# A change to a kernel

A Trainium2 kernel in raw Bass. Each change is traced through the code before it is run; then its result is given, and at the end why.

## The inputs

From the reference program:

~~~python
kernel_name = 'mk_vit_tower_postln_d1_tok_img256_r4_00bbb9'
~~~

The reference program's inputs, by name, type and shape:

~~~text
x: float32 [64, 64, 64, 1]
L0_tok_p_w: float32 [32, 3]
L0_tok_p_b: float32 [32]
L0_tok_fw: float32 [4, 2, 32, 32, 12, 12, 2]
L0_tok_w1_w: float32 [4, 32, 32]
L0_tok_w1_b: float32 [4, 32]
L0_tok_w2_w: float32 [4, 32, 32]
L0_tok_w2_b: float32 [4, 32]
L0_tok_q1_w: float32 [4, 32]
L0_tok_q1_b: float32 [4]
L0_tok_q2_w: float32 [1, 4]
L0_tok_q2_b: float32 [1]
L0_attn_Wq_comp: float32 [64, 64]
L0_attn_Wkv_comp: float32 [64, 64]
L0_attn_Wqc: float32 [64, 48]
L0_attn_Wqr: float32 [64, 16]
L0_attn_Wkc: float32 [64, 48]
L0_attn_Wkr: float32 [64, 16]
L0_attn_Wv: float32 [64, 64]
L0_ffn_router_w1: float32 [64, 32]
L0_ffn_router_b1: float32 [32]
L0_ffn_router_w2: float32 [32, 6]
L0_ffn_router_b2: float32 [6]
L0_ffn_expert_w1: float32 [6, 64, 64]
L0_ffn_expert_b1: float32 [6, 64]
L0_ffn_expert_w2: float32 [6, 64, 64]
L0_ffn_expert_b2: float32 [6, 64]
L0_ffn_expert_w3: float32 [6, 64, 64]
L0_ffn_expert_b3: float32 [6, 64]
~~~

## The kernel

This version passes the check below. Parts that the changes do not touch are left out, as marked.

~~~python
from contextlib import ExitStack
import numpy as np
import concourse.bass as bass
from concourse import mybir
F32 = mybir.dt.float32
ALU = mybir.AluOpType
ACT = mybir.ActivationFunctionType
AX = mybir.AxisListType
B, S, C, L, NQ = 64, 64, 32, 4, 4
NKX, NKY = 24, 12
BP = B // 2
OG = C // 4
K6 = NKY // 2
PM = K6 * 2 * NKX
D, E, HID, RH = 64, 6, 64, 32
HR = 16
NEG = -3.0e38
LAYOUT = [("ident", 128), ("row_inv", 128), ("col_inv", 256), ("col_fwd", 64), ("row_fwd", 224),
          ("one", 128), ("gx_part", 4), ("gy_row", 32), ("same", 16), ("rep", 128), ("pick_out", 128),
          ("gmodes", PM), ("quarter", 4), ("of_pair", BP),
          ("cos_q", 64), ("sin_q", 64), ("cos_k", 64), ("sin_k", 64), ("causal", 64), ("rank", 6)]
AT = {}
for _name, _width in LAYOUT:
    AT[_name] = (sum(w for n, w in LAYOUT[:len(AT)]), _width)
NCONST = sum(w for _, w in LAYOUT)
def constants():
    f = {n: np.zeros((128, w), np.float64) for n, w in LAYOUT}
    kx = np.array(list(range(12)) + list(range(-12, 0)))
    ky = np.arange(NKY)
    pos = np.arange(S)
    tx = 2 * np.pi * np.outer(kx, pos) / S
    ty = 2 * np.pi * np.outer(ky, pos) / S
    f["ident"][:] = np.eye(128)
    for b in range(2):
        f["row_inv"][b * 24:b * 24 + 24, b * 64:b * 64 + 64] = np.cos(tx) / 8
        f["row_inv"][48 + b * 24:72 + b * 24, b * 64:b * 64 + 64] = -np.sin(tx) / 8
    v = np.zeros((K6, 2, 2, 4, 2, 2, S))
    for k in range(NKY):
        w = (1.0 if k == 0 else 2.0) / 8
        for o in range(4):
            v[k % K6, k // K6, 0, o, o // 2, o % 2] = w * np.cos(ty[k])
            v[k % K6, k // K6, 1, o, o // 2, o % 2] = w * np.sin(ty[k])
    f["col_inv"][:96] = v.reshape(96, 256)
    c = np.zeros((2, S, 2, 2, NKY))
    order = [K6 * (m % 2) + m // 2 for m in range(NKY)]
    for o in range(2):
        c[o, :, o, 0] = np.cos(ty[order]).T / 8
        c[o, :, o, 1] = -np.sin(ty[order]).T / 8
    f["col_fwd"][:, :48] = c.reshape(128, 48)
    d = np.zeros((2, 128, 112))
    for b in range(2):
        r = slice(b * 64, b * 64 + 64)
        re, im = slice(b * 24, b * 24 + 24), slice(64 + b * 24, 88 + b * 24)
        d[0, r, re], d[0, r, im] = np.cos(tx).T / 8, -np.sin(tx).T / 8
        d[1, r, re], d[1, r, im] = np.sin(tx).T / 8, np.cos(tx).T / 8
    f["row_fwd"][:] = d.transpose(1, 0, 2).reshape(128, 224)
    grid = np.linspace(0.0, 1.0, S, dtype=np.float32)
    p = np.arange(128)
    f["one"][:] = 1
# ... lines 60 to 64 left out
    k_yh, k_x0 = p // 32 % 2, p % 2
    e = np.zeros((128, 2, 2, 2, 2))
    for v in range(2):
        e[p, v, v, k_yh, k_x0] = 1
    f["same"][:] = e.reshape(128, 16)
    r = np.zeros((C, 2, 2, 2, OG, 2))
    for ch in range(C):
        r[ch, ch % 2, :, ch // 2 % 2, ch // 4, :] = 1
    f["rep"][:C] = r.reshape(C, 128)
    fields = np.stack([np.tile(grid[:, None], (1, S)), np.tile(grid[None], (S, 1)), np.ones((S, S))])
    m = np.fft.fft2(fields.astype(np.float64))[:, kx][:, :, ky] / S
# ... lines 76 to 82 left out
    f["of_pair"][:] = (p[:, None] % 32) == np.arange(32)
    g = np.zeros((128, 2, 2, 32))
    for xl in range(2):
        g[p, yh, xl, 8 * xt + 4 * xv + 2 * xl + x0] = 1
    f["pick_out"][:] = g.reshape(128, 128)
    half = HR // 2
    theta = (1.0 / (np.float32(10000.0) ** (np.arange(half, dtype=np.float32) / np.float32(half)))).astype(np.float32)
    ang = (pos.astype(np.float32)[:, None] * theta[None]).astype(np.float32)
    cos, sin = np.ones((64, S)), np.zeros((64, S))
    for i in range(half):
        for s in range(2):
            cos[48 + 2 * i + s] = np.cos(ang[:, i])
            sin[48 + 2 * i + s] = (-1, 1)[s] * np.sin(ang[:, i])
    for n, m in (("cos", cos), ("sin", sin)):
        f[n + "_k"][:] = np.tile(m, (2, 1))
        f[n + "_q"][:] = np.tile(m, (2, 1)) / np.sqrt(D)
    f["causal"][:] = np.where(np.arange(64)[None] > (p % 64)[:, None], NEG, 0)
    f["rank"][:] = np.arange(E, 0, -1)
    return np.concatenate([f[n] for n, _ in LAYOUT], 1).astype(np.float32)
SMALL = [("px", 32), ("q1T", 4), ("w2n", L * 32), ("comps", 8), ("q1b", 1), ("q2", 1), ("q2b", 1),
         ("b1", L * 2), ("w2b", L), ("WqcT", 64), ("WkvcT", 64), ("Wq", 64), ("Wqs", 64),
         ("Wk", 64), ("Wks", 64), ("Wv", 64), ("rw1", 32), ("rw2", 6), ("rb1", 1), ("rb2", 6),
         ("eb1", 3), ("eb2", 3), ("eb3", 384)]
SAT = {}
for _name, _width in SMALL:
    SAT[_name] = (sum(w for n, w in SMALL[:len(SAT)]), _width)
NSMALL = sum(w for _, w in SMALL)
def program(nc, x, fw, w12, pT, small, ew, const, out):
    with ExitStack() as ctx:
        def sb(name, *shape):
            return ctx.enter_context(nc.sbuf_tensor(name, [128, *shape], F32))
        def sem(name):
            return ctx.enter_context(nc.semaphore(name))
        ps = ctx.enter_context(nc.psum_tensor("ps", [128, 8, 512], F32))
        cs = sb("cs", NCONST)
        sm = sb("sm", NSMALL)
        def K(name):
            a, w = AT[name]
            return cs[:, a:a + w]
        def W(name):
            a, w = SAT[name]
            return sm[:, a:a + w]
        H = sb("H", BP, K6, 2, NKX)
        Z = sb("Z", K6, NKX, BP, 2)
        G = sb("G", BP, 2, 4, 32)
        fws = sb("fws", K6 * NKX, 2, C)
        w1c = sb("w1c", 2, 128)
        w2c = sb("w2c", 128)
        pbd = sb("pbd", 128)
        dc = sb("dc", 2, K6, 2, NKX)
        qs_all = sb("qs_all", L, 2, 8, NQ)
        qs = sb("qs", 2, 8, NQ)
        Z1 = sb("Z1", K6, 2, 2, NKX)
        Zt = sb("Zt", OG, K6 * 2 * 2, 4)
        V = sb("V", OG, 128)
        R = sb("R", 2, 32, 2, OG, 2)
        RT = sb("RT", 2, 2, 4, 2, 64)
        US = sb("US", OG, 128)
        U = sb("U", 2 * NKY, C)
        XS = sb("XS", NKY, 2, C)
        XT = sb("XT", PM)
        q1w2 = U[0:32, 0, 0:L * NQ]
        comp = sb("comp", 12)
        gxp = sb("gxp", 4)
        S0 = sb("S0", 4, 32)
        XN = R[:].rearrange("p a b c d e -> p (a b c d e)")
        XNT = RT[:].rearrange("p a b c d e -> p (a b c d e)")
        HC = Z1[:].rearrange("p a b c d -> p (a b c d)")[:, 0:PM]
        PSEL = Z[:].rearrange("p a b c d -> p (a b c d)")[:, 0:BP * 128]
        load_s = sem("load_s")
        load_fw = sem("load_fw")
        load_w12 = sem("load_w12")
        load_p = sem("load_p")
        load_x = sem("load_x")
        load_xg = sem("load_xg")
        wr_zero = sem("wr_zero")
        w_neg = sem("w_neg")
        w1_neg = sem("w1_neg")
# ... lines 161 to 166 left out
        g_init = sem("g_init")
        mix_pe = sem("mix_pe")
        z_act = sem("z_act"); z_dve = sem("z_dve")
        dc_ready = sem("dc_ready")
        h_whole = sem("h_whole")
        pe_w1 = sem("pe_w1"); pe_t = sem("pe_t"); pe_a = sem("pe_a"); pe_b = sem("pe_b")
        pe_c = sem("pe_c"); pe_tu = sem("pe_tu"); pe_d = sem("pe_d")
        pe_t2 = sem("pe_t2"); pe_w2 = sem("pe_w2"); pe_g = sem("pe_g")
        z1_re = sem("z1_re"); z1_im = sem("z1_im"); zt_0 = sem("zt_0"); zt_1 = sem("zt_1")
        v_ready = sem("v_ready")
        r_ready = sem("r_ready"); us_ready = sem("us_ready"); rt_ready = sem("rt_ready"); u_ready = sem("u_ready")
        x_re = sem("x_re"); x_im = sem("x_im"); xt_ready = sem("xt_ready"); h_add = sem("h_add"); g_add = sem("g_add")
        stored = sem("stored")
        waited = sem("waited")
        tail_load = sem("tail_load")
        def r_part(h, q):
            return R[:].rearrange("p i g h o x -> p h o (i g) x")[:, h, 4 * q:4 * q + 4]
        def zt_copy(copy, half):
            src = ps[0:96, 4 + half, 0:384].rearrange("p (a g o) -> p g a o", g=OG, o=4)
            return copy(Zt[0:96, :, 12 * half:12 * half + 12, :], src)
        def xs_copy(copy, ri):
            return copy(XS[0:48, :, ri, :], ps[64 * ri:64 * ri + 48, 6, 0:384].rearrange("p (a c) -> p a c", c=C))
        block = ctx.enter_context(nc.Block())
        xg = x.rearrange("b (h t l z) (u y) o -> u z h l t b (y o)", h=2, t=8, l=2, u=2)
        Zf = Z[:].rearrange("p a b c d -> p (a b c d)")
        Hf = H[:].rearrange("p a b c d -> p (a b c d)")
        Ff = fws[:].rearrange("p a b c -> p (a b c)")
        NT = 16 * 128
        TOK, XTT, QT, KT = [Zf[:, NT * i:NT * i + NT] for i in range(4)]
        VT, PR, PT, Y1 = [Hf[:, NT * i:NT * i + NT] for i in range(4)]
        N1, N1T, T0, T1 = [Ff[:, NT * i:NT * i + NT] for i in range(4)]
        RHS = QT
        H1 = [KT[:, 512 * i:512 * i + 512] for i in range(3)]
        H2 = [VT[:, 512 * i:512 * i + 512] for i in range(3)]
        GP = PR[:, 0:1536]
        fo = sb("fo", 2, 2, 32)
        wb = sb("wb", 5, 128)
        wr1 = sb("wr1", 64)
        wr2 = sb("wr2", 2, E)
        ew1 = R[:].rearrange("p a b c d e -> p (a b c d e)")[:, 0:384]
        ew2 = R[:].rearrange("p a b c d e -> p (a b c d e)")[:, 384:768]
        ew3 = R[:].rearrange("p a b c d e -> p (a b c d e)")[:, 768:1152]
        st = sb("st", 4, 32)
        gt = sb("gt", 6, 32, E)
        gm = sb("gm", 6, 32)
        names = ["t_load", "w_ps", "w_rdy", "relu_a", "relu_d", "fo_rdy", "h_ps", "h_sb", "xt_ps", "xt_sb",
                 "qk_ps", "qk_mul", "qk_sb", "v_ps", "v_sb", "s_ps", "s_sh", "p_exp", "p_sb", "pt_ps", "pt_sb", "o_ps",
                 "ln_c", "ln_sq", "ln_v", "ln_std", "n1_sb", "nt_ps", "nt_sb", "rh_ps", "rh_sb", "lg_ps",
                 "lg_sh", "lg_exp", "g_dif", "g_exp", "gate", "l1_ps", "l1_sb", "l2_ps", "l2_sb", "l3_ps", "l3_rd", "y_sb"]
        T = {n: sem("t_" + n) for n in names}
        @block.sync
        def _(sp):
            sp.dma_start(XN.rearrange("p (b y) -> p b y", y=S), x.rearrange("(b i) x y o -> (i x) b (y o)", i=2)).then_inc(load_x, 16)
            sp.dma_start(cs[:], const).then_inc(load_s, 16)
            sp.dma_start(sm[:], small).then_inc(load_s, 16)
            sp.wait_ge(wr_zero, 1)
            for b in range(4):
                sp.dma_start(pbd[3 * b:3 * b + 3, 32 * b:32 * b + 32], pT).then_inc(load_p, 16)
            def layer_w12(l):
                for kyp in range(2):
                    for ri in range(2):
                        r = 64 * kyp + 32 * ri
                        sp.dma_start(w1c[r:r + 32, 0, r:r + 32], w12[bass.ds(l, 1), 0, :, :].rearrange("a i o -> (a i) o")).then_inc(load_w12, 16)
                        q = 64 * kyp + 32 * (1 - ri)
                        sp.dma_start(w1c[r:r + 32, 1, q:q + 32], w12[bass.ds(l, 1), 0, :, :].rearrange("a i o -> (a i) o")).then_inc(load_w12, 16)
                        sp.dma_start(w2c[r:r + 32, r:r + 32], w12[bass.ds(l, 1), 1, :, :].rearrange("a i o -> (a i) o")).then_inc(load_w12, 16)
            sp.dma_start(fws[:].rearrange("p a b c -> p (a b c)"), fw[0]).then_inc(load_fw, 16)
            layer_w12(0)
            with sp.Fori(0, L - 1) as l:
                sp.wait_ge(mix_pe, (l + 1) * 18)
                sp.dma_start(fws[:].rearrange("p a b c -> p (a b c)"), fw[bass.ds(l + 1, 1)].rearrange("a p n -> (a p) n")).then_inc(load_fw, 16)
                sp.wait_ge(pe_w2, (l + 1) * BP)
                layer_w12(l + 1)
            sp.wait_ge(mix_pe, L * 18)
            XG = fws[:].rearrange("p a b c -> p (a b c)")[:, 0:BP * 256].rearrange("p (b h l y) -> p h l b y", h=2, l=2, y=32)
            for q in range(NQ):
                for u in range(2):
                    for z in range(2):
                        for xh in range(2):
                            for xl in range(2):
                                r = 8 * u + 4 * z + q
                                sp.dma_start(XG[r:r + 113:16, xh, xl], xg[u, z, xh, xl]).then_inc(load_xg, 16)
            sp.wait_ge(pe_g, L * BP)
            sp.wait_ge(T["w_rdy"], 1)
            sp.dma_start(ew1, ew[:, 0:384]).then_inc(T["t_load"], 16)
            for e in range(E):
                r, q = slice(64 * (e % 2), 64 * (e % 2) + 64), 128 * (e // 2) + 64 * (e % 2)
                sp.dma_start(ew2[r, q:q + 64], ew[r, 384 + 64 * (e // 2):448 + 64 * (e // 2)]).then_inc(T["t_load"], 16)
                sp.dma_start(ew3[r, q:q + 64], ew[r, 576 + 64 * (e // 2):640 + 64 * (e // 2)]).then_inc(T["t_load"], 16)
            sp.wait_ge(T["y_sb"], 1)
            od = out.rearrange("(h p i) x d -> p i x h d", p=2, i=2)
            for p in range(2):
                for i in range(2):
                    sp.dma_start(od[p, i], N1[64 * p:64 * p + 64, :].rearrange("p (h i d) -> p i h d", i=2, d=D)[:, i]).then_inc(stored, 16)
            sp.wait_ge(stored, 64)
        @block.tensor
        def _(pe):
            mm = pe.matmul
            def own_wait():
                pe.sem_inc(waited, 1)
            pe.wait_ge(load_s, 32)
            for l in range(L):
                a = mm(ps[0:32, 0, 4 * l:4 * l + 4], W("w2n")[0:32, 32 * l:32 * l + 32], W("q1T")[0:32, :], start=True, stop=True)
            a.then_inc(setup_pe, 1)
            pe.wait_ge(setup_dve, 1)
            mm(ps[:, 1, 0:16], K("rep")[0:32, :], q1w2, start=True, stop=True)
            mm(ps[:, 2, 0:8], XT[0:32, 0:128], W("comps")[0:32, :], start=True, stop=True).then_inc(setup_pe, 1)
            pe.wait_ge(load_x, 16)
            pe.wait_ge(setup_dve, 2)
# ... lines 276 to 290 left out
            pe.wait_ge(load_p, 64)
            mm(ps[:, 4, 0:PM], pbd[0:12, :], K("gmodes")[0:12, :], start=True, stop=True).then_inc(hc_ps, 1)
            pe.wait_ge(e_dve, 4)
            for j in range(2):
# ... lines 295 to 299 left out
            xs = XS[0:48].rearrange("p (k a) b c -> p k (a b c)", a=2)
            for k in range(K6):
                a = pe.transpose(ps[:, 7, 48 * k:48 * k + 48], xs[:, k], K("ident")[0:48, 0:48])
            a.then_inc(e_pe, 1)
            pe.wait_ge(e_act, 5)
            pe.wait_ge(psel_ready, 1)
            for t in range(BP):
                if t >= 4:
                    pe.wait_ge(h0_sb, t - 3)
                mm(ps[:, t % 4, 0:PM], PSEL[:, 128 * t:128 * t + 128], XT[:, :], start=True, stop=True).then_inc(h0_ps, 1)
            def front(n, t):
                src = Z[:, :, :, bass.ds(t, 1), :]
                for ri in range(2):
                    a = mm(ps[:, 4 + ri, 0:PM], w1c[:, ri, :], src.rearrange("p k x a b -> p k (a b) x"), start=True, stop=True)
                a.then_inc(pe_w1, 1)
            def front_t(n):
                pe.wait_ge(z1_re, n + 1)
                pe.wait_ge(z1_im, n + 1)
                for k in range(K6):
                    a = pe.transpose(ps[0:96, 4 + k // 3, 128 * (k % 3):128 * (k % 3) + 128],
                                     Z1[:, k].rearrange("p a b c -> p (a b c)"), K("ident"))
                a.then_inc(pe_t, 1)
            def front_a(n):
                pe.wait_ge(zt_0, n + 1)
                pe.wait_ge(zt_1, n + 1)
                for og in range(OG):
                    a = mm(ps[0:96, 4 + og // 4, 128 * (og % 4):128 * (og % 4) + 128],
                           Zt[0:96, og].rearrange("p a b -> p (a b)"), K("row_inv")[0:96, :], start=True, stop=True)
                    if og % 4 == 3:
                        a.then_inc(pe_a, 1)
            def back1(n):
                pe.wait_ge(v_ready, 2 * n + 2)
                for q in range(2):
                    for h in range(2):
                        if q == 1 and h == 1:
                            pe.wait_ge(g_add, n + 1)
                        mm(ps[:, 2 * q + h, :], K("col_inv")[0:96, 128 * h:128 * h + 128],
                           V[0:96, 4 * q:4 * q + 4, :].rearrange("p a b -> p (a b)"), start=True, stop=True).then_inc(pe_b, 1)
            def back2(n):
                pe.wait_ge(h_add, n + 1)
                for q in range(2):
                    pe.wait_ge(r_ready, 4 * n + 2 * q + 2)
                    own_wait()
                    for h in range(2):
                        a = mm(ps[64 * h:64 * h + 64, 6 + q, :], K("col_fwd"),
                               r_part(h, q), start=True, stop=True)
                    a.then_inc(pe_c, 1)
            def back3(n):
                for q in range(2):
                    pe.wait_ge(us_ready, 2 * n + q + 1)
                    for og in range(4):
                        a = pe.transpose(ps[:, 6 + q, 128 * og:128 * og + 128], US[:, 4 * q + og, :], K("ident"))
                    a.then_inc(pe_tu, 1)
            def grow(n, v):
                if v == 0:
                    pe.wait_ge(rt_ready, 2 * n + 2)
                for xt in range(4):
                    a = mm(ps[32 * xt:32 * xt + 32, 3, 0:256], qs[:, v].rearrange("p a b -> p (a b)"),
                           RT[:, :, :, xt, v, :], start=(v == 0), stop=(v == 1))
                if v == 1:
                    a.then_inc(pe_g, 1)
            def back4(n):
                pe.wait_ge(u_ready, n + 1)
                for j in range(2):
                    a = mm(ps[0:112, 6, 0:384], K("row_fwd")[:, 112 * j:112 * j + 112],
                           U[:, NKY * j:NKY * j + NKY, :].rearrange("p a b -> p (a b)"), start=(j == 0), stop=(j == 1))
                a.then_inc(pe_d, 1)
# ... lines 367 to 370 left out
                xs = XS[0:48].rearrange("p (k a) b c -> p k (a b c)", a=2)
                for k in range(K6):
                    a = pe.transpose(ps[:, 7, 48 * k:48 * k + 48], xs[:, k], K("ident")[0:48, 0:48])
                a.then_inc(pe_t2, 1)
                grow(n, 1)
                pe.wait_ge(xt_ready, n + 1)
                mm(ps[:, 6, 0:PM], w2c[:, :], XT[:, :], start=True, stop=True).then_inc(pe_w2, 1)
            with pe.Fori(0, L) as l:
                pe.wait_ge(h_whole, l + 1)
                pe.wait_ge(load_fw, l * 16 + 16)
                pe.wait_ge(w_neg, l * 2 + 2)
                for m in range(18):
# ... lines 383 to 385 left out
                    for s in range(8):
                        k, kxi = divmod(8 * m + s, NKX)
                        for kyp in range(2):
                            r = slice(64 * kyp, 64 * kyp + 64)
                            a = mm(ps[r, m % 4, 64 * s:64 * s + 64], fws[r, 8 * m + s].rearrange("p a b -> p (a b)"),
                                   H[r, :, k, :, kxi], start=True, stop=True)
                    a.then_inc(mix_pe, 1)
                pe.wait_ge(z_act, l * 9 + 9)
                pe.wait_ge(z_dve, l * 9 + 9)
                pe.wait_ge(q_cur, l + 1)
                pe.wait_ge(load_w12, l * 192 + 192)
                pe.wait_ge(w1_neg, l * 2 + 2)
                front(l * BP, 0)
                front_t(l * BP)
                front_a(l * BP)
                with pe.Fori(0, BP - 1) as t:
                    n = l * BP + t
                    back1(n)
                    front(n + 1, t + 1)
                    back2(n)
# ... lines 406 to 415 left out
            for w, name in enumerate(("Wq", "Wqs", "Wk", "Wks", "Wv")):
                for i in range(2):
                    a = mm(ps[64 * i:64 * i + 64, 0, 64 * w:64 * w + 64], W("WqcT" if w < 2 else "WkvcT")[0:64, :], W(name)[0:64, :], start=True, stop=True)
            a.then_inc(T["w_ps"], 1)
            pe.wait_ge(T["fo_rdy"], 1)
            g6 = G[:].rearrange("p (h r) i (a b) y -> p h r i a b y", r=2, a=2)
            for j in range(4):
# ... lines 423 to 431 left out
                a.then_inc(T["h_ps"], 1)
            def turn(bank0, src, ready, done, free=None):
                for j in range(4):
                    if free is not None:
                        pe.wait_ge(*free)
                    pe.wait_ge(ready, j + 1)
                    for k in range(4):
                        c = 512 * j + 128 * k
                        a = pe.transpose(ps[:, bank0 + j, 128 * k:128 * k + 128], src[:, c:c + 128], K("ident"))
                    a.then_inc(done, 1)
# ... lines 442 to 444 left out
            for j in range(4):
                if j >= 2:
                    pe.wait_ge(T["qk_mul"], 4 * j - 4)
                for w in range(4):
                    mm(ps[:, 4 * (j % 2) + w, :], wb[:, w, :], XTT[:, 512 * j:512 * j + 512], start=True, stop=True).then_inc(T["qk_ps"], 1)
            for j in range(4):
                pe.wait_ge(T["qk_mul"], 9 + j)
# ... lines 452 to 481 left out
            for j in range(4):
                pe.wait_ge(T["nt_sb"], j + 1)
                mm(ps[0:64, 4 + j, :], wr1[:, :], N1T[:, 512 * j:512 * j + 512], start=True, stop=True).then_inc(T["rh_ps"], 1)
            pe.wait_ge(T["rh_sb"], 4)
            for g in range(16):
# ... lines 487 to 490 left out
            for n in range(8):
                i, j = n // 4, n % 4
                r = slice(64 * i, 64 * i + 64)
                for p in range(3):
                    m = 3 * n + p
                    if m >= 2:
                        pe.wait_ge(T["l1_sb"], m - 1)
                    mm(ps[:, m % 2, :], ew1[r, 128 * p:128 * p + 128], N1T[r, 512 * j:512 * j + 512], start=True, stop=True).then_inc(T["l1_ps"], 1)
                for p in range(3):
                    m = 3 * n + p
                    pe.wait_ge(T["l1_sb"], m + 1)
                    if m >= 2:
                        pe.wait_ge(T["l2_sb"], m - 1)
                    mm(ps[:, 2 + m % 2, :], ew2[:, 128 * p:128 * p + 128], H1[p], start=True, stop=True).then_inc(T["l2_ps"], 1)
                for p in range(3):
                    pe.wait_ge(T["l2_sb"], 3 * n + p + 1)
                    if n:
                        pe.wait_ge(T["l3_rd"], 3 * n - 2 + p)
                    mm(ps[:, 4 + p, :], K("one")[0:1, :], W("eb3")[0:1, 128 * p:128 * p + 128].unsqueeze(1).to_broadcast([1, 4, 128]),
                       start=True, stop=False, skip_group_check=True)
                    for k in range(4):
                        a = mm(ps[:, 4 + p, 128 * k:128 * k + 128], H2[p][:, 128 * k:128 * k + 128], ew3[:, 128 * p:128 * p + 128],
                               start=False, stop=True, skip_group_check=True)
                    a.then_inc(T["l3_ps"], 1)
        @block.scalar
        def _(act):
            cp = act.copy
            for j in range(2):
                act.wait_ge(e_pe, 2 * j + 1)
                cp(XNT[:, 1024 * j:1024 * j + 512], ps[:, 2 * j, :]).then_inc(e_act, 1)
            act.wait_ge(e_pe, 5)
            cp(US[:, 0:4, :].rearrange("p a b -> p (a b)"), ps[:, 4, :]).then_inc(e_act, 1)
            act.wait_ge(e_pe, 9)
            xs_copy(act.copy, 1).then_inc(e_act, 1)
            act.wait_ge(e_pe, 10)
            cp(XT[:, :], ps[:, 7, 0:PM]).then_inc(e_act, 1)
            def back_a(n):
                for q in range(2):
                    for h in range(2):
                        act.wait_ge(pe_b, 4 * n + 2 * q + h + 1)
                        act.activation(r_part(h, q), ps[:, 2 * q + h, :].rearrange("p (g a x) -> p g a x", g=4, x=2), ACT.Relu).then_inc(r_ready, 1)
            def back_b(n):
                for q in range(2):
                    act.wait_ge(pe_c, 2 * n + q + 1)
                    cp(US[:, 4 * q:4 * q + 4, :].rearrange("p a b -> p (a b)"), ps[:, 6 + q, :]).then_inc(us_ready, 1)
            def front_z(n):
                act.wait_ge(pe_t, n + 1)
                zt_copy(act.copy, 0).then_inc(zt_0, 1)
            def front_v(n):
                for q in range(2):
                    act.wait_ge(pe_a, 2 * n + q + 1)
                    cp(V[0:96, 4 * q:4 * q + 4, :].rearrange("p a b -> p (a b)"), ps[0:96, 4 + q, :]).then_inc(v_ready, 1)
            def back_c(n):
                act.wait_ge(pe_d, n + 1)
                xs_copy(act.copy, 1).then_inc(x_im, 1)
                act.wait_ge(pe_t2, n + 1)
                cp(XT[:, :], ps[:, 7, 0:PM]).then_inc(xt_ready, 1)
            with act.Fori(0, L) as l:
                for m in range(0, 18, 2):
                    act.wait_ge(mix_pe, l * 18 + m + 1)
                    cp(Z[:].rearrange("p a b c d -> p (a b c d)")[:, 512 * m:512 * m + 512], ps[:, m % 4, :]).then_inc(z_act, 1)
                front_z(l * BP)
                front_v(l * BP)
                with act.Fori(0, BP - 1) as t:
                    n = l * BP + t
                    back_a(n)
                    back_b(n)
                    front_z(n + 1)
                    front_v(n + 1)
                    back_c(n)
                n = l * BP + (BP - 1)
# ... lines 562 to 566 left out
            for j in range(4):
                c = slice(2048 * j, 2048 * j + 2048)
                act.wait_ge(T["relu_d"], j + 1)
                act.activation(gf[:, c], gf[:, c], ACT.Relu).then_inc(T["relu_a"], 1)
# ... lines 571 to 573 left out
            for j in range(4):
                act.wait_ge(T["xt_ps"], j + 1)
                cp(XTT[:, 512 * j:512 * j + 512], ps[:, j, :]).then_inc(T["xt_sb"], 1)
            for j in range(4):
                act.wait_ge(T["v_ps"], j + 1)
                cp(VT[:, 512 * j:512 * j + 512], ps[:, j, :]).then_inc(T["v_sb"], 1)
            for j in range(4):
                act.wait_ge(T["s_sh"], j + 1)
                c = slice(512 * j, 512 * j + 512)
                act.activation(PR[:, c], T0[:, c], ACT.Exp).then_inc(T["p_exp"], 1)
            for j in range(4):
                act.wait_ge(T["pt_ps"], j + 1)
                cp(PT[:, 512 * j:512 * j + 512], ps[:, j, :]).then_inc(T["pt_sb"], 1)
            def ln_act(k):
                act.wait_ge(T["ln_c"], k + 1)
                act.activation(T1, T0, ACT.Square).then_inc(T["ln_sq"], 1)
                act.wait_ge(T["ln_v"], k + 1)
                act.activation(st[:, 2, :], st[:, 1, :], ACT.Sqrt).then_inc(T["ln_std"], 1)
            ln_act(0)
            for j in range(4):
                act.wait_ge(T["nt_ps"], j + 1)
                cp(N1T[:, 512 * j:512 * j + 512], ps[:, j, :]).then_inc(T["nt_sb"], 1)
            for j in range(4):
                act.wait_ge(T["rh_ps"], j + 1)
                act.activation(RHS[0:64, 512 * j:512 * j + 512], ps[0:64, 4 + j, :], ACT.Relu, bias=W("rb1")[0:64, :]).then_inc(T["rh_sb"], 1)
            act.wait_ge(T["lg_sh"], 1)
            act.activation(gt[:, 1], gt[:, 0], ACT.Exp).then_inc(T["lg_exp"], 1)
            act.wait_ge(T["g_dif"], 1)
            act.activation(gm[:, 3], gm[:, 2], ACT.Exp).then_inc(T["g_exp"], 1)
# ... lines 603 to 611 left out
        def _(ve):
            chain = [0]
            step = sem("ve_step")
            def then(ins):
                chain[0] += 1
                ins.then_inc(step, 1)
                ve.wait_ge(step, chain[0])
            tt, ts, cp = ve.tensor_tensor, ve.tensor_scalar, ve.tensor_copy
            ve.wait_ge(load_s, 32)
            cp(XT[0:32, 0:128].rearrange("p (a q) -> p a q", q=4), W("q1T")[0:32, :].unsqueeze(1).to_broadcast([32, 32, 4]))
            ve.wait_ge(setup_pe, 1)
            cp(q1w2, ps[0:32, 0, 0:16]).then_inc(setup_dve, 1)
            ve.memset(dc[:], 0.0)
            ve.wait_ge(setup_pe, 2)
            for l in range(L):
                tt(qs_all[:, l].rearrange("p v m q -> p (v m) q"), ps[:, 1, 4 * l:4 * l + 4].unsqueeze(1).to_broadcast([128, 16, 4]),
                   K("same").unsqueeze(2).to_broadcast([128, 16, 4]), ALU.mult)
            then(cp(comp[:, 0:8], ps[:, 2, 0:8]))
            then(ve.reduce_sum(comp[:, 8:9], comp[:, 3:8], AX.X))
            then(tt(comp[:, 9:10], comp[:, 8:9], W("q1b"), ALU.add))
            then(ts(gxp[:, :], K("gx_part"), comp[:, 1:2], comp[:, 9:10], ALU.mult, ALU.add))
            for xr in range(4):
                a = ts(S0[:, xr, :], K("gy_row"), comp[:, 2:3], gxp[:, xr:xr + 1], ALU.mult, ALU.add)
            a.then_inc(setup_dve, 1)
            for j in range(2):
                ve.wait_ge(e_pe, 2 * j + 2)
                cp(XNT[:, 1024 * j + 512:1024 * j + 1024], ps[:, 2 * j + 1, :]).then_inc(e_dve, 1)
            ve.wait_ge(e_pe, 6)
            cp(US[:, 4:8, :].rearrange("p a b -> p (a b)"), ps[:, 5, :]).then_inc(e_dve, 1)
            dst = U[:].rearrange("p m (j h k o) -> p j h k o m", j=2, h=2, o=2)
            for j in range(2):
                ve.wait_ge(e_pe, 7 + j)
                src = ps[:, 6 + j, :].rearrange("p (k h m) -> p k h m", k=4, h=2)
                for h in range(2):
                    a = cp(dst[:, j, h], src[:, :, h, 0:48].rearrange("p k (o m) -> p k o m", o=2))
            a.then_inc(e_dve, 1)
            ve.wait_ge(hc_ps, 1)
            cp(HC, ps[:, 4, 0:PM])
            ve.wait_ge(e_pe, 9)
            xs_copy(cp, 0).then_inc(e_dve, 1)
            pb = V[:].rearrange("p a b -> p (a b)")[:, 0:128]
            then(tt(pb.rearrange("p (a c) -> p a c", a=4), K("quarter").unsqueeze(2).to_broadcast([128, 4, 32]),
                    W("px").unsqueeze(1).to_broadcast([128, 4, 32]), ALU.mult))
            for t in range(BP):
                a = ts(PSEL[:, 128 * t:128 * t + 128], pb, K("of_pair")[:, t:t + 1], None, ALU.mult)
            a.then_inc(psel_ready, 1)
            for t in range(BP):
                ve.wait_ge(h0_ps, t + 1)
                tt(H[:, t].rearrange("p a b c -> p (a b c)"), ps[:, t % 4, 0:PM], HC, ALU.add).then_inc(h0_sb, 1)
            ve.wait_ge(g_init, 1)
            ve.wait_ge(h0_sb, BP)
# ... lines 663 to 665 left out
            def z1(n):
                for ri in range(2):
                    tgt = Z1[:, :, ri].rearrange("p k i x -> p k (i x)")
                    if ri == 0:
                        ve.wait_ge(pe_w1, n + 1)
                    tt(tgt, ps[:, 4 + ri, 0:PM].rearrange("p (k m) -> p k m", k=K6), dc[:, ri].rearrange("p k i x -> p k (i x)"),
                       ALU.add).then_inc((z1_re, z1_im)[ri], 1)
            def turn_r(n, i):
                if i == 0:
                    ve.wait_ge(r_ready, 4 * n + 4)
                ve.transpose(RT[:, i].rearrange("p a b c d -> p (a b c d)"), R[:, i].rearrange("p a b c d -> p (a b c d)")).then_inc(rt_ready, 1)
            def front_z(n):
                ve.wait_ge(pe_t, n + 1)
                zt_copy(cp, 1).then_inc(zt_1, 1)
            def back_u(n):
                for q in range(2):
                    ve.wait_ge(pe_tu, 2 * n + q + 1)
                    src = ps[:, 6 + q, :].rearrange("p (g h m) -> p g h m", g=4, h=2)
                    dst = U[:].rearrange("p m (g h o) -> p g h o m", g=OG, h=2)
                    for h in range(2):
                        ins = cp(dst[:, 4 * q:4 * q + 4, h], src[:, :, h, 0:48].rearrange("p g (o m) -> p g o m", o=2))
                ins.then_inc(u_ready, 1)
            def back_c(n, t):
                ve.wait_ge(pe_d, n + 1)
                xs_copy(cp, 0).then_inc(x_re, 1)
                ve.wait_ge(pe_g, n + 1)
                gd = G[:, bass.ds(t, 1)].rearrange("p a i x y -> p (a i x y)")
                tt(gd, gd, ps[:, 3, 0:256], ALU.add).then_inc(g_add, 1)
                ve.wait_ge(pe_w2, n + 1)
                hd = H[:, bass.ds(t, 1)].rearrange("p a k i x -> p (a k i x)")
                tt(hd, hd, ps[:, 6, 0:PM], ALU.add).then_inc(h_add, 1)
            with ve.Fori(0, L) as l:
                ve.wait_ge(h_whole, l + 1)
                b1v = W("b1")[:, bass.ds(l * 2, 2)]
                ts(dc[:, :, 0, :, 0], b1v.unsqueeze(2).to_broadcast([128, 2, 2]), float(S), None, ALU.mult).then_inc(dc_ready, 1)
                for m in range(1, 18, 2):
                    ve.wait_ge(mix_pe, l * 18 + m + 1)
                    cp(Z[:].rearrange("p a b c d -> p (a b c d)")[:, 512 * m:512 * m + 512], ps[:, m % 4, :]).then_inc(z_dve, 1)
                ve.wait_ge(dc_ready, l + 1)
                z1(l * BP)
                front_z(l * BP)
                with ve.Fori(0, BP - 1) as t:
                    n = l * BP + t
                    z1(n + 1)
                    turn_r(n, 0)
                    front_z(n + 1)
                    back_u(n)
                    turn_r(n, 1)
                    back_c(n, t)
                n = l * BP + (BP - 1)
                turn_r(n, 0)
                turn_r(n, 1)
                back_u(n)
                back_c(n, BP - 1)
                ve.wait_ge(h_add, l * BP + BP + 1)
                hdc = H[0:32, :, 0, :, 0]
                ve.scalar_tensor_tensor(out=hdc, in0=W("w2b")[0:32, bass.ds(l, 1)].unsqueeze(2).to_broadcast([32, BP, 2]), scalar=float(S), in1=hdc,
                                        op0=ALU.mult, op1=ALU.add).then_inc(h_whole, 1)
# ... lines 724 to 727 left out
            for j in range(4):
                c = slice(2048 * j, 2048 * j + 2048)
                ve.scalar_tensor_tensor(out=gf[:, c], in0=Ff[:, c], scalar=comp[:, 0:1], in1=gf[:, c], op0=ALU.mult, op1=ALU.add).then_inc(T["relu_d"], 1)
            ve.wait_ge(pe_g, L * BP)
# ... lines 732 to 735 left out
            for i in range(2):
                r = slice(64 * i, 64 * i + 64)
                cp(wr1[r, 32 * i:32 * i + 32], W("rw1")[r, :])
                cp(wr2[32 * i:32 * i + 32, i, :], W("rw2")[32 * i:32 * i + 32, :])
            ve.wait_ge(T["w_ps"], 1)
            for i in range(2):
                r = slice(64 * i, 64 * i + 64)
                a = cp(wb[r, :, 64 * i:64 * i + 64], ps[r, 0, 0:320].rearrange("p (a b) -> p a b", a=5))
            a.then_inc(T["w_rdy"], 1)
            b8 = [128, 8, 64]
# ... lines 746 to 753 left out
            for j in range(4):
# ... lines 755 to 758 left out
                then(ve.reduce_max(st[:, 0, 8 * j:8 * j + 8], t0, AX.X))
                tt(t0, t0, st[:, 0, 8 * j:8 * j + 8].unsqueeze(2).to_broadcast(b8), ALU.subtract).then_inc(T["s_sh"], 1)
            for j in range(4):
                c = slice(512 * j, 512 * j + 512)
# ... lines 763 to 765 left out
                then(ve.reciprocal(st[:, 2, 8 * j:8 * j + 8], st[:, 1, 8 * j:8 * j + 8]))
                tt(pj, pj, st[:, 2, 8 * j:8 * j + 8].unsqueeze(2).to_broadcast(b8), ALU.mult).then_inc(T["p_sb"], 1)
            for j in range(4):
                c = slice(512 * j, 512 * j + 512)
# ... lines 770 to 773 left out
            def layernorm(k, y, n):
                y3, t3, q3, n3 = [v.rearrange("p (a b) -> p a b", b=64) for v in (y, T0, T1, n)]
                then(ve.reduce_sum(st[:, 0, :], y3, AX.X))
                then(ts(st[:, 0, :], st[:, 0, :], 1.0 / D, None, ALU.mult))
                tt(t3, y3, st[:, 0, :].unsqueeze(2).to_broadcast(b32), ALU.subtract).then_inc(T["ln_c"], 1)
                ve.wait_ge(T["ln_sq"], k + 1)
                then(ve.reduce_sum(st[:, 1, :], q3, AX.X))
                ts(st[:, 1, :], st[:, 1, :], 1.0 / D, 1e-5, ALU.mult, ALU.add).then_inc(T["ln_v"], 1)
                ve.wait_ge(T["ln_std"], k + 1)
                then(ve.reciprocal(st[:, 3, :], st[:, 2, :]))
                return tt(n3, t3, st[:, 3, :].unsqueeze(2).to_broadcast(b32), ALU.mult)
# ... lines 785 to 787 left out
            def per_token(v):
                return v.unsqueeze(2).to_broadcast(b6)
# ... lines 790 to 792 left out
            then(ve.reduce_max(gm[:, 0], lg, AX.X))
            tt(lg, lg, per_token(gm[:, 0]), ALU.subtract).then_inc(T["lg_sh"], 1)
            ve.wait_ge(T["lg_exp"], 1)
            then(ve.reduce_sum(gm[:, 0], ex, AX.X))
            then(ve.reciprocal(gm[:, 1], gm[:, 0]))
            then(tt(pr, ex, per_token(gm[:, 1]), ALU.mult))
            def pick(p, best, sel):
                then(ve.reduce_max(best, p, AX.X))
                then(tt(tmp, p, per_token(best), ALU.is_equal))
                then(tt(tmp, tmp, rank, ALU.mult))
                then(ve.reduce_max(gm[:, 5], tmp, AX.X))
                then(tt(sel, tmp, per_token(gm[:, 5]), ALU.is_equal))
            pick(pr, gm[:, 0], sel1)
            then(ve.scalar_tensor_tensor(out=pr, in0=sel1, scalar=-2.0, in1=pr, op0=ALU.mult, op1=ALU.add))
            pick(pr, gm[:, 1], sel2)
            tt(gm[:, 2], gm[:, 1], gm[:, 0], ALU.subtract).then_inc(T["g_dif"], 1)
            ve.wait_ge(T["g_exp"], 1)
            then(ts(gm[:, 4], gm[:, 3], 1.0, None, ALU.add))
# ... lines 811 to 813 left out
            then(tt(sel2, sel2, per_token(gm[:, 5]), ALU.mult))
            tt(lg, sel1, sel2, ALU.add).then_inc(T["gate"], 1)
            ve.wait_ge(T["gate"], 1)
            gate = lg.rearrange("p (h i) e -> p h i e", i=2)
# ... lines 818 to 834 left out
        def _(po):
            po.memset(w1c[:], 0.0)
            po.memset(w2c[:], 0.0)
            po.memset(pbd[:], 0.0).then_inc(wr_zero, 1)
            po.wait_ge(wr_zero, 1)
            po.wait_ge(setup_dve, 2)
            po.tensor_copy(G[:].rearrange("p b i x y -> p (b i) (x y)"), S0[:].rearrange("p x y -> p (x y)").unsqueeze(1).to_broadcast([128, 2 * BP, 128])).then_inc(g_init, 1)
            po.wait_ge(g_init, 1)
            with po.Fori(0, L) as l:
                po.wait_ge(load_fw, l * 16 + 16)
                po.sem_inc(waited, 1)
                for kyp in range(2):
                    r = slice(64 * kyp + 32, 64 * kyp + 64)
                    po.tensor_scalar(fws[r, :, 0, :], fws[r, :, 0, :], -1.0, None, ALU.mult).then_inc(w_neg, 1)
                    po.wait_ge(w_neg, l * 2 + kyp + 1)
                    po.sem_inc(waited, 1)
                po.wait_ge(load_w12, l * 192 + 192)
                po.sem_inc(waited, 1)
                for kyp in range(2):
                    r = slice(64 * kyp + 32, 64 * kyp + 64)
                    po.tensor_scalar(w1c[r, 0, :], w1c[r, 0, :], -1.0, None, ALU.mult).then_inc(w1_neg, 1)
                    po.wait_ge(w1_neg, l * 2 + kyp + 1)
                    po.sem_inc(waited, 1)
                po.wait_ge(h_whole, l + 1)
                po.sem_inc(waited, 1)
                po.tensor_copy(qs[:].rearrange("p a b c -> p (a b c)"), qs_all[:, bass.ds(l, 1)].rearrange("p a b c d -> p (a b c d)")).then_inc(q_cur, 1)
                po.wait_ge(q_cur, l + 1)
                po.sem_inc(waited, 1)
            for j in range(4):
                c = slice(512 * j, 512 * j + 512)
                po.wait_ge(T["qk_mul"], 4 * j + 2)
                po.tensor_tensor(QT[:, c], QT[:, c], T0[:, c], ALU.add).then_inc(T["qk_sb"], 1)
                po.wait_ge(T["qk_mul"], 4 * j + 4)
                po.tensor_tensor(KT[:, c], KT[:, c], T1[:, c], ALU.add).then_inc(T["qk_sb"], 1)
def kernel(**inputs):
# ... lines 870 to 881 left out
    def put(name, v, r0=0):
        c, width = SAT[name]
        v = np.asarray(v).reshape(-1, width)
        small[r0:r0 + v.shape[0], c:c + width] = v
    put("px", np.tile(t["p_w"][:, 0], (128, 1)))
# ... lines 887 to 889 left out
    put("q1b", np.tile(t["q1_b"], 32))
    put("q2", np.tile(t["q2_w"][0], 32))
    put("q2b", np.tile(t["q2_b"], 128))
# ... lines 893 to 906 left out
    put("rb2", np.tile(ff["router_b2"], (128, 1)))
# ... lines 908 to 910 left out
    e1 = np.tile(ff["expert_w1"].transpose(1, 0, 2).reshape(D, E * HID), (2, 1))
# ... lines 912 to 917 left out
    for name, v in arrays.items():
        v = np.ascontiguousarray(v)
        maps["in_" + name] = v
        args.append(nc.dram_tensor("in_" + name, v.shape, mybir.dt.from_np(v.dtype), kind="ExternalInput").ap())
    o = nc.dram_tensor("out_0", (B, S, S), F32, kind="ExternalOutput").ap()
# ... lines 923 to 926 left out
~~~

## The check

Each version is built for the chip and then run in the instruction-level simulator with its race detector on. The run must end, and the outputs must be finite and agree with the reference within bounds. A version can fail by a data race, a semaphore race, a deadlock, NaN or inf, wrong values, a read of memory that it has not written, or a refusal by the build. The simulator fills memory that was never written with NaN and refuses most reads of bytes that still belong to an earlier tile. The race detector takes semaphore waits and drains, with what follows from them, as order. Queue order serves between TensorE's matmuls and transposes, except in the row-tile case below; on another engine it does not order a compute instruction's write after an earlier compute instruction's read, whatever the distance. It also counts as data races, when nothing orders them, two engines on one PSUM bank and 32-partition quadrant, reads included; two matmuls from different row tiles of one tiling mode into one bank and quadrant; and two Pool instructions in which different Q7 cores both read or both write the same 16 partitions, the cores being counted from each operand's start partition. A wait on an engine's compute instruction covers its earlier compute instructions. Most reads of SBUF or PSUM bytes last written under another tensor's name are refused, padding included.

## Change 1, to the kernel above

~~~diff
--- before.py
+++ after.py
@@ -3,6 +3,7 @@
 import concourse.bass as bass
 from concourse import mybir
 F32 = mybir.dt.float32
+F32R = mybir.dt.float32r
 ALU = mybir.AluOpType
 ACT = mybir.ActivationFunctionType
 AX = mybir.AxisListType
@@ -15,7 +16,7 @@
 D, E, HID, RH = 64, 6, 64, 32
 HR = 16
 NEG = -3.0e38
-LAYOUT = [("ident", 128), ("row_inv", 128), ("col_inv", 256), ("col_fwd", 64), ("row_fwd", 224),
+LAYOUT = [("ident", 128), ("row_inv", 128), ("col_inv", 128), ("col_fwd", 64), ("row_fwd", 224),
           ("one", 128), ("gx_part", 4), ("gy_row", 32), ("same", 16), ("rep", 128), ("pick_out", 128),
           ("gmodes", PM), ("quarter", 4), ("of_pair", BP),
           ("cos_q", 64), ("sin_q", 64), ("cos_k", 64), ("sin_k", 64), ("causal", 64), ("rank", 6)]
@@ -34,13 +35,13 @@
     for b in range(2):
         f["row_inv"][b * 24:b * 24 + 24, b * 64:b * 64 + 64] = np.cos(tx) / 8
         f["row_inv"][48 + b * 24:72 + b * 24, b * 64:b * 64 + 64] = -np.sin(tx) / 8
-    v = np.zeros((K6, 2, 2, 4, 2, 2, S))
+    v = np.zeros((K6, 2, 2, 2, 2, S))
     for k in range(NKY):
         w = (1.0 if k == 0 else 2.0) / 8
-        for o in range(4):
-            v[k % K6, k // K6, 0, o, o // 2, o % 2] = w * np.cos(ty[k])
-            v[k % K6, k // K6, 1, o, o // 2, o % 2] = w * np.sin(ty[k])
-    f["col_inv"][:96] = v.reshape(96, 256)
+        for o in range(2):
+            v[k % K6, k // K6, 0, o, o] = w * np.cos(ty[k])
+            v[k % K6, k // K6, 1, o, o] = w * np.sin(ty[k])
+    f["col_inv"][:48] = f["col_inv"][64:112] = v.reshape(48, 128)
     c = np.zeros((2, S, 2, 2, NKY))
     order = [K6 * (m % 2) + m // 2 for m in range(NKY)]
     for o in range(2):
@@ -109,8 +110,8 @@
 NSMALL = sum(w for _, w in SMALL)
 def program(nc, x, fw, w12, pT, small, ew, const, out):
     with ExitStack() as ctx:
-        def sb(name, *shape):
-            return ctx.enter_context(nc.sbuf_tensor(name, [128, *shape], F32))
+        def sb(name, *shape, dtype=F32):
+            return ctx.enter_context(nc.sbuf_tensor(name, [128, *shape], dtype))
         def sem(name):
             return ctx.enter_context(nc.semaphore(name))
         ps = ctx.enter_context(nc.psum_tensor("ps", [128, 8, 512], F32))
@@ -133,8 +134,9 @@
         qs_all = sb("qs_all", L, 2, 8, NQ)
         qs = sb("qs", 2, 8, NQ)
         Z1 = sb("Z1", K6, 2, 2, NKX)
-        Zt = sb("Zt", OG, K6 * 2 * 2, 4)
-        V = sb("V", OG, 128)
+        Zt = sb("Zt", OG, 2, 32, 2)
+        V = sb("V", 2, OG, 128, dtype=F32R)
+        ci = sb("ci", 2, 128, dtype=F32R)
         R = sb("R", 2, 32, 2, OG, 2)
         RT = sb("RT", 2, 2, 4, 2, 64)
         US = sb("US", OG, 128)
@@ -148,6 +150,7 @@
         XN = R[:].rearrange("p a b c d e -> p (a b c d e)")
         XNT = RT[:].rearrange("p a b c d e -> p (a b c d e)")
         HC = Z1[:].rearrange("p a b c d -> p (a b c d)")[:, 0:PM]
+        pb = Z1[:].rearrange("p a b c d -> p (a b c d)")[:, PM:PM + 128]
         PSEL = Z[:].rearrange("p a b c d -> p (a b c d)")[:, 0:BP * 128]
         load_s = sem("load_s")
         load_fw = sem("load_fw")
@@ -173,7 +176,8 @@
         pe_c = sem("pe_c"); pe_tu = sem("pe_tu"); pe_d = sem("pe_d")
         pe_t2 = sem("pe_t2"); pe_w2 = sem("pe_w2"); pe_g = sem("pe_g")
         z1_re = sem("z1_re"); z1_im = sem("z1_im"); zt_0 = sem("zt_0"); zt_1 = sem("zt_1")
-        v_ready = sem("v_ready")
+        v_first = sem("v_first"); v_rest = sem("v_rest")
+        ci_first = sem("ci_first"); ci_rest = sem("ci_rest")
         r_ready = sem("r_ready"); us_ready = sem("us_ready"); rt_ready = sem("rt_ready"); u_ready = sem("u_ready")
         x_re = sem("x_re"); x_im = sem("x_im"); xt_ready = sem("xt_ready"); h_add = sem("h_add"); g_add = sem("g_add")
         stored = sem("stored")
@@ -182,8 +186,9 @@
         def r_part(h, q):
             return R[:].rearrange("p i g h o x -> p h o (i g) x")[:, h, 4 * q:4 * q + 4]
         def zt_copy(copy, half):
-            src = ps[0:96, 4 + half, 0:384].rearrange("p (a g o) -> p g a o", g=OG, o=4)
-            return copy(Zt[0:96, :, 12 * half:12 * half + 12, :], src)
+            src = ps[0:96, 4 + half, 0:384].rearrange("p (a g o) -> p g a o", g=2 * OG, o=2)
+            return copy(Zt[0:96].rearrange("p g h a o -> p (g h) a o")[:, :, 12 * half:12 * half + 12, :], src)
+        HB = (slice(0, 48), slice(64, 112))
         def xs_copy(copy, ri):
             return copy(XS[0:48, :, ri, :], ps[64 * ri:64 * ri + 48, 6, 0:384].rearrange("p (a c) -> p a c", c=C))
         block = ctx.enter_context(nc.Block())
@@ -207,7 +212,7 @@
         ew2 = R[:].rearrange("p a b c d e -> p (a b c d e)")[:, 384:768]
         ew3 = R[:].rearrange("p a b c d e -> p (a b c d e)")[:, 768:1152]
         st = sb("st", 4, 32)
-        gt = sb("gt", 6, 32, E)
+        gt = RT[:].rearrange("p a b c d e -> p (a b c d e)")[:, 0:6 * 32 * E].rearrange("p (a b c) -> p a b c", a=6, b=32)
         gm = sb("gm", 6, 32)
         names = ["t_load", "w_ps", "w_rdy", "relu_a", "relu_d", "fo_rdy", "h_ps", "h_sb", "xt_ps", "xt_sb",
                  "qk_ps", "qk_mul", "qk_sb", "v_ps", "v_sb", "s_ps", "s_sh", "p_exp", "p_sb", "pt_ps", "pt_sb", "o_ps",
@@ -323,18 +328,20 @@
                 pe.wait_ge(zt_0, n + 1)
                 pe.wait_ge(zt_1, n + 1)
                 for og in range(OG):
-                    a = mm(ps[0:96, 4 + og // 4, 128 * (og % 4):128 * (og % 4) + 128],
-                           Zt[0:96, og].rearrange("p a b -> p (a b)"), K("row_inv")[0:96, :], start=True, stop=True)
+                    a = mm(ps[0:112, 4 + og // 4, 128 * (og % 4):128 * (og % 4) + 128],
+                           Zt[0:96, og].rearrange("p h a b -> p (h a b)")[:, 0:112], K("row_inv")[0:96, :], start=True, stop=True)
                     if og % 4 == 3:
                         a.then_inc(pe_a, 1)
             def back1(n):
-                pe.wait_ge(v_ready, 2 * n + 2)
                 for q in range(2):
                     for h in range(2):
+                        pe.wait_ge(v_rest, 4 * n + 2 * q + h + 1)
                         if q == 1 and h == 1:
                             pe.wait_ge(g_add, n + 1)
-                        mm(ps[:, 2 * q + h, :], K("col_inv")[0:96, 128 * h:128 * h + 128],
-                           V[0:96, 4 * q:4 * q + 4, :].rearrange("p a b -> p (a b)"), start=True, stop=True).then_inc(pe_b, 1)
+                        for part in range(2):
+                            a = mm(ps[:, 2 * q + h, :], ci[0:112, part, :],
+                                   V[0:112, h, 4 * q:4 * q + 4, :].rearrange("p a b -> p (a b)"), start=(part == 0), stop=(part == 1))
+                        a.then_inc(pe_b, 1)
             def back2(n):
                 pe.wait_ge(h_add, n + 1)
                 for q in range(2):
@@ -393,6 +400,7 @@
                 pe.wait_ge(z_act, l * 9 + 9)
                 pe.wait_ge(z_dve, l * 9 + 9)
                 pe.wait_ge(q_cur, l + 1)
+                pe.wait_ge(ci_rest, 1)
                 pe.wait_ge(load_w12, l * 192 + 192)
                 pe.wait_ge(w1_neg, l * 2 + 2)
                 front(l * BP, 0)
@@ -515,6 +523,8 @@
         @block.scalar
         def _(act):
             cp = act.copy
+            act.wait_ge(load_s, 32)
+            cp(ci[:, 0, :], K("col_inv")).then_inc(ci_first, 1)
             for j in range(2):
                 act.wait_ge(e_pe, 2 * j + 1)
                 cp(XNT[:, 1024 * j:1024 * j + 512], ps[:, 2 * j, :]).then_inc(e_act, 1)
@@ -539,7 +549,8 @@
             def front_v(n):
                 for q in range(2):
                     act.wait_ge(pe_a, 2 * n + q + 1)
-                    cp(V[0:96, 4 * q:4 * q + 4, :].rearrange("p a b -> p (a b)"), ps[0:96, 4 + q, :]).then_inc(v_ready, 1)
+                    for h in range(2):
+                        cp(V[HB[h], h, 4 * q:4 * q + 4, :].rearrange("p a b -> p (a b)"), ps[HB[h], 4 + q, :]).then_inc(v_first, 1)
             def back_c(n):
                 act.wait_ge(pe_d, n + 1)
                 xs_copy(act.copy, 1).then_inc(x_im, 1)
@@ -619,6 +630,10 @@
             tt, ts, cp = ve.tensor_tensor, ve.tensor_scalar, ve.tensor_copy
             ve.wait_ge(load_s, 32)
             cp(XT[0:32, 0:128].rearrange("p (a q) -> p a q", q=4), W("q1T")[0:32, :].unsqueeze(1).to_broadcast([32, 32, 4]))
+            ve.wait_ge(ci_first, 1)
+            tt(ci[:, 1, :], K("col_inv"), ci[:, 0, :], ALU.subtract)
+            ve.memset(Zt[:], 0.0)
+            ve.memset(V[:], 0.0).then_inc(ci_rest, 1)
             ve.wait_ge(setup_pe, 1)
             cp(q1w2, ps[0:32, 0, 0:16]).then_inc(setup_dve, 1)
             ve.memset(dc[:], 0.0)
@@ -649,7 +664,6 @@
             cp(HC, ps[:, 4, 0:PM])
             ve.wait_ge(e_pe, 9)
             xs_copy(cp, 0).then_inc(e_dve, 1)
-            pb = V[:].rearrange("p a b -> p (a b)")[:, 0:128]
             then(tt(pb.rearrange("p (a c) -> p a c", a=4), K("quarter").unsqueeze(2).to_broadcast([128, 4, 32]),
                     W("px").unsqueeze(1).to_broadcast([128, 4, 32]), ALU.mult))
             for t in range(BP):
@@ -677,6 +691,12 @@
             def front_z(n):
                 ve.wait_ge(pe_t, n + 1)
                 zt_copy(cp, 1).then_inc(zt_1, 1)
+            def front_v(n):
+                for q in range(2):
+                    for h in range(2):
+                        ve.wait_ge(v_first, 4 * n + 2 * q + h + 1)
+                        tt(V[HB[1 - h], h, 4 * q:4 * q + 4, :].rearrange("p a b -> p (a b)"), ps[HB[h], 4 + q, :],
+                           V[HB[h], h, 4 * q:4 * q + 4, :].rearrange("p a b -> p (a b)"), ALU.subtract).then_inc(v_rest, 1)
             def back_u(n):
                 for q in range(2):
                     ve.wait_ge(pe_tu, 2 * n + q + 1)
@@ -704,6 +724,7 @@
                 ve.wait_ge(dc_ready, l + 1)
                 z1(l * BP)
                 front_z(l * BP)
+                front_v(l * BP)
                 with ve.Fori(0, BP - 1) as t:
                     n = l * BP + t
                     z1(n + 1)
@@ -711,6 +732,7 @@
                     front_z(n + 1)
                     back_u(n)
                     turn_r(n, 1)
+                    front_v(n + 1)
                     back_c(n, t)
                 n = l * BP + (BP - 1)
                 turn_r(n, 0)
~~~

### Trace

1. The hunks, in diff order.
- F32R names float32r.
- LAYOUT: `col_inv` narrows from 256 to 128 columns.
- constants: `v` becomes 48x128, stored at rows 0:48 and 64:112.
- `sb` gains a dtype.
- Buffers: `Zt` becomes [8,2,32,2], `V` becomes [2,8,128] F32R, and `ci` [2,128] F32R is new.
- `pb` moves from `V` to the tail of `Z1`.
- Semaphores: `v_ready` goes; `v_first`, `v_rest`, `ci_first` and `ci_rest` arrive.
- `zt_copy` and `HB`: new padded layout.
- `gt` becomes a view of `RT`.
- front_a writes 112 partitions of banks 4 and 5; back1 issues two F32R matmuls per bank (banks 0-3).
- PE gains a wait on `ci_rest`.
- ScalarE fills `ci[:,0]`, and its front_v makes four copies.
- VectorE fills `ci[:,1]`, clears `Zt` and `V`, and gains front_v in the prologue and in the loop.

2. Is the new Zt index right? The old channel was 4*og+o. The source is now split `g=2 * OG, o=2`, so (g h) is 2*og+h and the channel is 4*og+2h+o, as before. Each half holds 384/32 = 12 values of a, going to a = 0..11 and 12..23 of 32. Flat per og, h steps 64 and a steps 2, so valid columns are 0..47 and 64..111. `[:, 0:112]` takes both plus columns 48..63, which only `ve.memset(Zt[:], 0.0)` writes. Output rows are 64h + 2a + o. The index closes.

3. Does col_inv match those rows? `v` has shape (6,2,2,2,2,64): row = ((k*2+kyp)*2+ri)*2+o, which is 2a+o with a = (k,kyp,ri); column = o*64+s. Both halves carry the same block, rows 48..63 and 112..127 are zero. The old 256 columns split as h*128; now h selects a V block instead, and both give the same [o,s] output rows in bank 2q+h. Other constants index through `AT`, which is recomputed.

4. Does the split sum correctly? For h=0, ScalarE writes rounded values to V[0:48,0] from PSUM rows 0:48, and VectorE writes the remainder to V[64:112,0]. For h=1 the hi part lies at 64:112 and the remainder at 0:48. Since `ci` repeats in both row blocks, part 0 gives (hi+lo)*ci_hi and part 1 gives (hi+lo)*ci_lo. The two matmuls are one group, `start=(part == 0), stop=(part == 1)`, over the full bank, with no other group interleaved there. Precision therefore stays near fp32 even though each operand is rounded.

5. Who writes every byte read by back1? V rows 48:64 come from `ve.memset(V[:], 0.0)`; `ci` is whole, [128] rows in both parts. `cp(ci[:, 0, :], ...)` waits load_s 32 and fires ci_first. VectorE waits on that, writes part 1, clears Zt and V, and the last of these fires ci_rest, covering the earlier ones. PE waits `ci_rest, 1` before front. ScalarE's first Zt and V writes need pe_t and pe_a, both later on PE, so neither memset races a copy.

6. Is the new VectorE operand legal? `tt(V[HB[1 - h], ...], ps[HB[h], ...], V[HB[h], ...])` has one PSUM and one SBUF input, which the Trainium skill allows: at most one tensor input from PSUM. Inputs start together at 0 or 64, the output at 64 or 0, 48 partitions each, within 128. `tt(ci[:,1], K, ci[:,0])` has both inputs at partition 0. The skill does not say whether memset takes float32r; nothing printed forbids it, and all producers of F32R tiles write that dtype.

7. Can ScalarE and VectorE meet on a bank and quadrant? In bank 4, ScalarE copies rows 0..47 (quadrants 0,1), fires v_first 4n+1, then rows 64..111 (quadrants 2,3). VectorE reads quadrants 0,1 after 4n+1 and quadrants 2,3 after 4n+2. Bank 5 waits 4n+3 and 4n+4. PE may be writing bank 5 while bank 4 is read; a different bank.

8. Could PE overwrite banks 4,5 early? front(n+1) follows back1(n), whose last wait is v_rest 4n+4, so all VectorE reads are done, and through v_first all ScalarE reads. For n=0 the waits are 1,2,3,4; n=1 needs 5..8; n=127 needs 512. VectorE calls front_v once per layer prologue and 31 times in its loop: 32*4 per layer, 512 in all.

9. Could V be rewritten under back1(n)? ScalarE's front_v(n+1) waits pe_a from front_a(n+1), issued on PE after back1(n); matmuls complete in program order by the skill. VectorE's write follows v_first. Its old read of V[HB[h]] is before v_rest(n), on which PE waited before front(n+1). Ordered.

10. Does front_v(n+1) ahead of back_c(n) deadlock? VectorE there needs v_first(n+1), so pe_a(n+1). ScalarE already ran front_v(n+1) before back_c(n), which makes x_im(n), so the passing PE order must issue front_a(n+1) before waiting for x_im. Inputs of front_a, zt_0 and zt_1, come earlier on both engines. back2(n) and back1(n) need h_add and g_add of n-1, made in the previous trip. PE lines 406-415 and part of back4 are left out, but this argument constrains them. grow(n,0) needs turn_r(n,1), still ahead of front_v. No cycle.

11. Is the `pb` move safe? Z1 has 576 floats; HC takes 0:288 and pb 288:416. All access to pb is on VectorE, with `then` between write and reads. z1 overwrites it only after pe_w1, behind PE's psel_ready wait. HC's readers finish before `h_whole`, ahead of front.

12. Is `gt` in RT safe? It needs 6*32*6 = 1152 of 2048 floats. RT's last reader is grow, and VectorE waits `pe_g, L*BP` in the tail before the gate stage; ScalarE's gt write follows lg_sh. The expert weights sit in R, not RT. The first write of lg is in lines left out, but after that wait in order.

13. Space: floats are 1758 cs, 1070 sm, 27648 for H, Z and fws, 8192 G. From w1c through Z1 come 1984; Zt, V and ci 3328; R and RT 4096; US through S0 2992. fo, wb, wr1, wr2, st and gm add 1164. The total is 52232 floats, 208928 bytes against about 208 KiB. It fits, 1024 bytes above the old sum. Semaphores grow by three.

14. Forecast: no fault emerged. The riskiest new access is VectorE's read of banks 4 and 5 alongside ScalarE, closed by `ve.wait_ge(v_first, 4 * n + 2 * q + h + 1)` and, toward PE, by `pe.wait_ge(v_rest, ...)`. The residue is builder acceptance of float32r memsets. A pass is expected.

Verdict before the run: it passes the check (chance of passing: 80 in 100).

### Result

The version was refused by the build.

~~~text
AssertionError: memset: ap has dtype dt.float32r, which MEMSET cannot write (the compiler back end fails NEFF generation with NCC_IXCG864, an ISA check); memset a float32 bitcast of the access pattern instead, ap.bitcast(dt.float32), which fills it with the constant's float32 bits (a float32r matmul truncates the low 12 mantissa bits of whatever the tile holds)
  line 945, in kernel: program(nc, *args, o)
  line 622, in program: @block.vector
  line 636, in _: ve.memset(V[:], 0.0).then_inc(ci_rest, 1)
~~~

## Trying a fix

The message names the memset at line 636, `ve.memset(V[:], 0.0).then_inc(ci_rest, 1)`. The change declared `V` with `dtype=F32R`, so `V[:]` is float32r, which MEMSET cannot write. Lines 622 and 945 only lead to that call. Step 6 asked about this dtype and let it pass; step 14 kept it as a residue.

The clear itself must stay: the copies and subtractions of front_v fill rows 0:48 and 64:112, while back1 reads `V[0:112, ...]`, so rows 48:64 need zeros. A repair has to write them through a float32 view of the same bytes. Declaring `V` as float32 instead would undo the rounded split. The other printed memsets, on `Zt`, `dc`, `w1c`, `w2c` and `pbd`, are on float32 buffers, and no printed memset touches `ci`.

~~~diff
--- before.py
+++ after.py
@@ -634,5 +634,5 @@
             tt(ci[:, 1, :], K("col_inv"), ci[:, 0, :], ALU.subtract)
             ve.memset(Zt[:], 0.0)
-            ve.memset(V[:], 0.0).then_inc(ci_rest, 1)
+            ve.memset(V[:].bitcast(F32), 0.0).then_inc(ci_rest, 1)
             ve.wait_ge(setup_pe, 1)
             cp(q1w2, ps[0:32, 0, 0:16]).then_inc(setup_dve, 1)
~~~

The memset now has a float32 output over the same 2048 elements per partition, and zero has no mantissa bits for a float32r matmul to truncate. Shape, space, engine order and the `ci_rest` increment stay the same. The remaining risk is a second fault behind this refusal: a producer rule for float32r operands, or a race around the split of `V`. The printed waits order those accesses, so a pass is likely. Chance of passing: 83 in 100.

The patched version passed the check.

The run confirms that the build takes the float32 view of `V` and that the version meets the whole check, race detector included; the patched version was not run on a chip. The patch cures the fault: the same bytes are cleared at the same place, `V` stays float32r for the split, and nothing of the change is given up. The second fault that the forecast weighed did not appear. Two sentences before the run were too strong. Rows 48:64 of `V` need only finite values, since `ci` is zero in those rows, and zeros are one such fill. The float32 view is one way for a memset, and not needed for every repair: the copy and the subtraction that fill `ci` write float32r and were accepted. The forecast also leaned on the tensor engine's loop, part of which is in left-out lines, so the order there is borne out by the run and not by the printed waits alone.

## Why change 1 failed

What decides the case is a rule on the output's dtype: a memset may not write float32r, whatever the value filled in. The rule comes from the builder's message, which also offers the float32 view as the way out. Before the change `V` was created as F32 and no printed memset wrote it, so the pairing could not arise.

On a chip. The build refuses this version, so no program exists and nothing reaches a chip.

The trace in hindsight. Step 6 went wrong. It put the right question, whether memset takes float32r, and closed it with "nothing printed forbids it". Step 14 named it again as "builder acceptance of float32r memsets" but still forecast a pass. The code showed that, among the printed memsets, only the one on `V` writes a float32r tile; the others, such as `ve.memset(dc[:], 0.0)`, write float32. That marked a pairing of instruction and dtype that no other printed line uses; the rule itself is in the message. Step 8 has a slip that does not bear on the result: the last wait of back1(n) is `pe.wait_ge(g_add, n + 1)`, which follows the wait on `v_rest` for 4n+4; its conclusion stands.

To carry over. When a change gives a tile the dtype float32r, check every instruction that writes the tile, its clearing memset included: MEMSET cannot write float32r, whatever the value, and a memset of such a tile can go through a float32 bitcast of the same bytes.
